# A change to a kernel

A Trainium2 kernel in raw Bass. Each change is traced through the code before it is run; then its result is given, and at the end why.

## The inputs

From the reference program:

~~~python
kernel_name = 'mk_gnn_resnorm_d2_gnn_r8_443f5c'
~~~

The reference program's inputs, by name, type and shape:

~~~text
x: float32 [12500, 128]
src: int32 [200000]
dst: int32 [200000]
edge_attr_16: float32 [200000, 16]
edge_type_9: int32 [200000]
L0_gnn_W_msg: float32 [128, 128]
L0_gnn_b_msg: float32 [128]
L0_gnn_edge_embed: float32 [9, 128]
L0_gnn_W_ih: float32 [384, 128]
L0_gnn_W_hh: float32 [384, 128]
L0_gnn_b_ih: float32 [384]
L0_gnn_b_hh: float32 [384]
L1_gnn_enc_w0: float32 [16, 128]
L1_gnn_enc_b0: float32 [128]
L1_gnn_w1_0: float32 [128, 256]
L1_gnn_b1_0: float32 [256]
L1_gnn_g0: float32 [256]
L1_gnn_be0: float32 [256]
L1_gnn_rm0: float32 [256]
L1_gnn_rv0: float32 [256]
L1_gnn_w2_0: float32 [256, 128]
L1_gnn_b2_0: float32 [128]
L1_gnn_enc_w: float32 [2, 16, 128]
L1_gnn_enc_b: float32 [2, 128]
L1_gnn_w1: float32 [2, 256, 256]
L1_gnn_b1: float32 [2, 256]
L1_gnn_g: float32 [2, 256]
L1_gnn_be: float32 [2, 256]
L1_gnn_rm: float32 [2, 256]
L1_gnn_rv: float32 [2, 256]
L1_gnn_w2: float32 [2, 256, 128]
L1_gnn_b2: float32 [2, 128]
~~~

## The kernel

This version passes the check below. Parts that the changes do not touch are left out, as marked.

~~~python
import concourse.bass as bass
from concourse import mybir
from concourse.alu_op_type import AluOpType as ALU
from contextlib import ExitStack
F32 = mybir.dt.float32
BF16 = mybir.dt.bfloat16
F16 = mybir.dt.float16
F32R = mybir.dt.float32r
U16 = mybir.dt.uint16
U8 = mybir.dt.uint8
I32 = mybir.dt.int32
ACT = mybir.ActivationFunctionType
X = mybir.AxisListType.X
P = 128
# ... lines 15 to 24 left out
GT = 4
GB = 7
NGR = NB // GB
J = 15
ND = NB * J
JX = J
XD = 4 * JX
QS0 = 16 * JX - 2
# ... lines 33 to 71 left out
NK = (NP + 511) // 512
class Sem:
    def __init__(self, sem):
        self.sem, self.total = sem, 0
    def inc(self, n=1):
        self.total += n
        return self.sem, n
class Later:
    def __init__(self, s, more=0):
        self.sem, self.base = s.sem, (s.base if isinstance(s, Later) else s.total) + more
class Window:
    def __init__(self, q, g0):
        self.q, self.g0 = q, g0
        self.dense = q < J
        self.lo = max(0, 64 * q - OFF_ROW)
        self.hi = 64 * q + 64 + OFF_ROW if self.dense else min(CP, 64 * q + 64 - OFF_ROW)
        self.n = self.hi - self.lo
        self.groups = self.n // GT
        self.fresh = q <= J
        self.end = min(C, 64 * q + 64 - OFF_ROW)
def windows():
    got, g0 = [], 0
    for q in range(25):
        got.append(Window(q, g0))
        g0 += got[-1].groups
    return got
WIN = windows()
NG = WIN[-1].g0 + WIN[-1].groups
HEAD = WIN[1].hi
CUTS = {0: [16, 36], 1: [36]}
class Piece:
    def __init__(self, w, a, b, n):
        self.w, self.a, self.b, self.n = w, a, b, n
        self.first, self.end = w.lo + a if w.dense else WIN[w.q - 1].end, min(w.lo + b, w.end)
def pieces():
    got = []
    for w in WIN:
        at = 0
        for b in CUTS.get(w.q, []) + [w.n]:
            got.append(Piece(w, at, b, len(got)))
            at = b
    return got
PIECES = pieces()
def ranked_beside(x, tile):
# ... lines 116 to 122 stand in the diff
HU = 13
def carries():
    on, n = [], 0
    for w in WIN:
        for i in range(w.groups):
            last = i == w.groups - 1 and (w.q + 1 >= 25 or WIN[w.q + 1].fresh)
            n += 0 if last else 1
            on.append((not last, n))
    return on
CARRY = carries()
class Unit:
    def __init__(self, j, u, c0):
        self.j, self.u, self.c0 = j, u, c0
        self.n = min(4, NB - 4 * u)
        self.pair = j // 2
        self.load = SG * self.pair + u
        self.half = 2 * self.pair + (u >= HU)
        self.at = 4 * (u % HU)
        self.first = j % 2 == 0
        self.turn = None
def units():
    got, c = [], 0
    for j in range(0, JX, 2):
        for u in range(SG):
            for k in range(j, min(j + 2, JX)):
                got.append(Unit(k, u, c))
                c += got[-1].n
    for s, x in enumerate(x for x in got if x.j < J):
        x.turn = s
    return got
UNITS = units()
TURNED = [x for x in UNITS if x.turn is not None]
CELLS = [(m, i) for m, x in enumerate(UNITS) for i in range(x.n)]
def last_unit(test):
    return max(m for m, x in enumerate(UNITS) if test(x))
def cells_to(m):
    return UNITS[m].c0 + UNITS[m].n
def pairs_to(m):
    return cells_to(m) // 2
NEA = (JX + 1) // 2 * 6
CUT_U = [0, 5, 9, HU, 17, 21, SG]
class Batch:
    def __init__(self, n, pair, u0, u1):
        self.n, self.pair, self.u0, self.u1 = n, pair, u0, u1
        self.half = 2 * pair + (u0 >= HU)
        self.at = 4 * (u0 - (HU if u0 >= HU else 0))
        self.w = min(4 * u1, NB) - 4 * u0
        self.js = min(2, JX - 2 * pair)
        self.start = next(m for m, x in enumerate(UNITS) if x.pair == pair and x.u == u0)
        high = max(self.start - 6, self.start - 2 * self.js * (u1 - u0) // 2, 0)
        mid = max(self.start - 4, high + 1) if n else 0
        self.steps = [high, mid + 1 if n else 0, mid, max(self.start - 1, mid + 3) if n else 0]
BATCH = [Batch(6 * p + i, p, a, b) for p in range((JX + 1) // 2) for i, (a, b) in enumerate(zip(CUT_U, CUT_U[1:]))]
def batch_of(x):
    return next(b for b in BATCH if b.pair == x.pair and b.u0 <= x.u < b.u1)
def batches_at(m, step):
# ... lines 179 to 187 stand in the diff
def beside():
    at, m, work = [], 0, 0
    for w in WIN:
        for i in range(w.groups):
            here = []
            if w.q > LAG:
                work += PACE / w.groups
            while m < len(UNITS) and work >= 3 and 2 * UNITS[m].pair + 1 <= w.q - LAG:
                work -= 3
                here.append(m)
                m += 1
            at.append(here)
    return at, list(range(m, len(UNITS)))
UNIT_AT, UNIT_REST = beside()
XAT = {6 + 2 * i: i for i in range(SG)}
def loaded(k):
    return 16 * sum(min(2, JX - 2 * (e // 2)) for e in range(k % 2, k + 1, 2))
def unit_turned(s):
    return 16 * (s // 2 + 1)
def tiles_in(q):
    return WIN[q].end - (WIN[q - 1].end if q else 0)
def scattered(q, part):
    return 16 * sum(1 for i in range(q % 3, q + 1, 3) for k in range(tiles_in(i)) if k // GT % 2 == part)
def scattered_to(q, quad):
    return (scattered(q - 3, quad % 2) if q >= 3 else 0) + 16 * GT * (quad // 2 + 1)
X_LOADS = [13, 12, 0, 0]
EDGE_LOADS = [13, 12]
def node_groups():
    by_counts, gathered = list(range(JX)), list(range(JX, SG))
    got = [by_counts.pop(0)]
    while by_counts or gathered:
        got += by_counts[:1] + gathered[:1]
        by_counts, gathered = by_counts[1:], gathered[1:]
    return got
class Nodes:
    def __init__(self, g, u, n0):
        self.g, self.u, self.n0, self.dense = g, u, n0, u < JX
        self.nb = 4 if u < SG - 1 else 2
        self.w = P * self.nb
NGRP, NODE = [], []
for _u in node_groups():
    NGRP.append(Nodes(len(NGRP), _u, len(NODE)))
    NODE += [(NGRP[-1], i) for i in range(NGRP[-1].nb)]
PLACE = {4 * x.u + i: x.n0 + i for x in NGRP for i in range(x.nb)}
def last_group(b):
    return min(4 * b + 5, NQ0 - 1)
def first_schedule():
    tiles, steps, base = [], [], -2
    for x in NGRP:
        at = 0 if x.u == 0 else QS0 if x.u == JX else 16 * x.u + 2
# ... lines 238 to 266 left out
        self.nb = self.w // P
# ... lines 268 to 308 left out
        self.sem, self.n = sem, 0
# ... lines 310 to 326 left out
        self.got = [Later(r, 16 * passes * slot_rows(i)) for i, r in enumerate(rows)]
        self.hot = sem(f"{name}_onehots")
        self.mm = sem(f"{name}_sums")
        self.add = sem(f"{name}_added")
# ... lines 331 to 344 left out
def general(nc, ctx, kept, used, gathers, x, dst, src, typ, ea, wmsgT, wihT, whhT, emb, bmsg, bih, bhh, encT, w1a, w1b, w2, pv, out):
    WM, WI, WH, EC, W1A, W1B, W2, MM, EB, PV, SCL, IOTA, DIF, TRI, IDN, ONE, V17, EP, ZER, FL, FW = kept.tensors
    PS = kept.banks
# ... lines 348 to 365 left out
    S_ = sb("S", [P, 4, GT, P])
# ... lines 367 to 509 left out
    def sort_vector(v, S, st):
# ... lines 511 to 575 left out
        for q in range(NG5):
# ... lines 577 to 584 left out
            v.tensor_reduce(RNK[k % 2][:, W5 * j:W5 * j + W5], PRD[q % 2], X, ALU.add).then_inc(st.sem.sem, 1)
# ... lines 586 to 600 left out
    def sort_tensor(t, S):
# ... lines 602 to 618 left out
        def add(to, rhs):
            return t.matmul(to, IDB[:], rhs, start=False, stop=True, skip_group_check=True)
        t.wait_ge(S.table.sem, S.table.base + 5)
        t.wait_ge(S.hot.sem, S.hot.base + W5)
        t.matmul(R, IDN[:], BASE[:, d, :].unsqueeze(1).broadcast_to([P, W5, NBIN]), start=True, stop=True,
                 skip_group_check=True)
# ... lines 625 to 732 left out
        for S in sorts:
# ... lines 734 to 814 left out
        for got in work:
# ... lines 816 to 818 left out
    def general_vector(v):
# ... lines 820 to 842 left out
        v.tensor_reduce(FW[:, 0:1], REL0[:, 0:C], X, ALU.max).then_inc(setup.sem, 1)
        v.tensor_reduce(FW[:, 1:2], REL0[:, 0:C], X, ALU.min).then_inc(setup.sem, 1)
# ... lines 845 to 914 left out
    def part1_scalar(s):
        s.wait_ge(scat_b.sem, scat_b.base + 16 * C)
        s.copy(BIG[32:41, NX:2 * NX], ZER[32:41, 0:1].broadcast_to([9, NX])).then_inc(cleared2.sem, 1)
        s.wait_ge(setup.sem, setup.base + SETUP_V17)
        s.copy(T17, V17[0:17, 2:3].broadcast_to([17, NP])).then_inc(cleared2.sem, 1)
# ... lines 920 to 923 left out
        def records(k):
# ... lines 925 to 928 left out
            s.copy(RECA[i][:, 0:u, 2:18], EAR[i][:, 0:u, :]).then_inc(rec_made.sem, 1)
            s.copy(RECA[i][:, 0:u, 0].bitcast(I32), DSTi[:, c0:c0 + u]).then_inc(rec_made.sem, 1)
            s.copy(RECA[i][:, 0:u, 1], RELS[:, c0:c0 + u]).then_inc(rec_made.sem, 1)
        records(0)
        made = 1
        for gr in range(NGR):
            sts = ST[gr % 2]
            for bi in range(GB):
# ... lines 937 to 942 left out
                s.copy(XMT[s2], PS[2 + s2][:, 0:2 * P]).then_inc(xmt_done.sem, 1)
# ... lines 944 to 954 left out
            for bi in range(GB):
                b = gr * GB + bi
                s.wait_ge(x1t_done.sem, x1t_done.base + b + 1)
                s.copy(AGG[:, b * P:(b + 1) * P], PS[bi % 2][:, 0:P]).then_inc(agg_set.sem, 1)
# ... lines 959 to 963 left out
    def general_scalar(s):
        s.wait_ge(setup.sem, setup.base + SETUP_ZER)
        s.copy(AGG, ZER[:, 0:1].broadcast_to([P, NX])).then_inc(cleared.sem, 1)
        s.copy(BIG[32:41, NX:2 * NX], ZER[32:41, 0:1].broadcast_to([9, NX])).then_inc(cleared.sem, 1)
# ... lines 968 to 974 left out
    def part2_scalar(s):
        for lay in range(3):
# ... lines 977 to 980 left out
            def chunk(i):
                s.wait_ge(ra_in[i % 3].sem, ra_in[i % 3].base + 16 * (i // 3 + 1))
                s.copy(IDXA[:, RC * i:RC * (i + 1)], RAR[i % 3][:, :, 0].bitcast(I32)).then_inc(ra_made.sem, 1)
                s.copy(RELA[:, RC * i:RC * (i + 1)], RAR[i % 3][:, :, 1]).then_inc(ra_made.sem, 1)
# ... lines 985 to 1017 left out
        for S in sorts:
# ... lines 1019 to 1061 left out
        for got in work:
# ... lines 1063 to 1264 left out
def program(nc, x, dst, src, typ, ea, wmsgT, wihT, whhT, emb, bmsg, bih, bhh, encT, w1a, w1b, w2, pv, out):
    ctx = ExitStack()
    with ctx:
# ... lines 1268 to 1280 left out
        ADd = nc.dram_tensor("x_sums", (P, 512 * JX), F32).ap()
# ... lines 1282 to 1311 left out
        PS = [ctx.enter_context(nc.psum_tensor(f"ps{i}", [P, 512], F32)) for i in range(8)]
# ... lines 1313 to 1339 left out
        MT = sb("MT", [P, 3, 1024], BF16, front)
# ... lines 1341 to 1381 left out
        EAS = [big(2 * 20 * 51 // 2).bitcast(BF16).rearrange("p (j c a k) -> p j c a k", j=2, a=3, k=17) for _ in range(2)]
        more = carve(WE)
        OHS = [t(GT * 66).bitcast(BF16).rearrange("p (c b) -> p c b", b=132) for t in (big, big, big, more)]
        OHD = [t(129).bitcast(BF16) for t in (big,) * 8 + (more,) * 4]
# ... lines 1386 to 1464 left out
        mt = sem("cells")
        mt_out = sem("cells_copied")
        mtb = sem("cells_widened")
        att_out = sem("cell_attr_sums_copied")
# ... lines 1469 to 1509 left out
        ea3 = sem("ea_low")
# ... lines 1511 to 1611 left out
        def window_places(v, x):
            w, at, sl = x.w, slice(x.a, x.b), slice(x.w.lo + x.a, x.w.lo + x.b)
            r, b = RNK[w.q % 2][:, at], B16[:, sl]
            t1, t2, t3 = (t[:, at] for t in TW)
            mk = MK[w.q % 2][:, at]
            v.wait_ge(dve.sem, dve.total)
            v.scalar_tensor_tensor(mk, r, float(128 if w.dense else 128 * K), mk, ALU.is_le, ALU.mult).then_inc(*dve.inc())
            ri, lo, hi = (i[:, at] for i in RI)
            v.scalar_tensor_tensor(t1, b, float(SKEW), r, ALU.mult, ALU.add).then_inc(*dve.inc())
            if not w.dense:
                v.tensor_scalar(hi, r, -1.0, None, ALU.add).then_inc(*dve.inc())
            v.wait_ge(dve.sem, dve.total)
            v.tensor_scalar(ri, t1, -1.0, None, ALU.add).then_inc(*dve.inc())
            if not w.dense:
                v.tensor_scalar(hi, hi, 7, None, ALU.logical_shift_right).then_inc(*dve.inc())
            v.wait_ge(dve.sem, dve.total)
            v.tensor_scalar(lo, ri, 127, None, ALU.bitwise_and).then_inc(*dve.inc())
            v.wait_ge(dve.sem, dve.total)
            v.scalar_tensor_tensor(t1, lo, float(NTQ), b if w.dense else hi, ALU.mult, ALU.add).then_inc(*dve.inc())
            if not w.dense:
                v.wait_ge(dve.sem, dve.total)
                v.scalar_tensor_tensor(t2, b, float(K), t1, ALU.mult, ALU.add).then_inc(*dve.inc())
            t2 = t1 if w.dense else t2
            v.wait_ge(dve.sem, dve.total)
            v.tensor_tensor(TW[1][:, at], t2, POSF[:, sl], ALU.subtract).then_inc(*dve.inc())
            v.wait_ge(dve.sem, dve.total)
            v.scalar_tensor_tensor(t3, TW[1][:, at], float(NB * w.q if w.dense else ND), mk, ALU.add, ALU.mult).then_inc(*dve.inc())
            v.wait_ge(dve.sem, dve.total)
            v.tensor_tensor(POSF[:, sl], POSF[:, sl], t3, ALU.add).then_inc(*dve.inc())
            v.wait_ge(dve.sem, dve.total)
            v.tensor_copy(POSI[:, x.first:x.end], POSF[:, x.first:x.end]).then_inc(*placed.inc())
        def rank_onehot(v, w, i):
            g = w.g0 + i
            if g >= 3:
                v.wait_ge(rank.sem, g - 2)
            for c in range(GT):
                at = GT * i + c
                got = v.tensor_scalar(OH[g % 3][:, c, :], IOTM[:, :, 0:NB // 7], KEY[w.q % 2][:, at:at + 1], None, ALU.is_equal)
            got.then_inc(*hot.inc())
        def cell_attrs_rest(v, b):
            mine = RECS[b.half % 2][:, 0:b.js, b.at:b.at + b.w, 2:19]
            v.wait_ge(ea1.sem, b.n + 1)
            v.tensor_tensor(mine, mine, EAS[b.n % 2][:, 0:b.js, 0:b.w, 0, :], ALU.subtract).then_inc(*ea1r.inc())
        def cell_attrs_low(v, b):
# ... lines 1656 to 1667 stand in the diff
                v.tensor_tensor(to, to, TAS[:, n % 2, 0:nb, :], ALU.add).then_inc(*dve.inc())
# ... lines 1669 to 1676 stand in the diff
                cell_attrs_low(v, b)
            if x.at == 0 and x.first:
                v.wait_ge(recs_in[k % 2].sem, loaded(k))
                if k >= 2:
                    v.wait_ge(ohd.sem, cells_to(last_unit(lambda y: y.half == k - 2)))
                w = 4 * HU if k % 2 == 0 else NB - 4 * HU
                js = min(2, JX - 2 * x.pair)
                to = RECS[k % 2][:, 0:js, 0:w, 0].bitcast(I32)
                odd, key = DSI[k % 2][:, 0:js, 0:w], DSK[k % 2][:, 0:js, 0:w]
                v.tensor_scalar(odd, to, 1, None, ALU.bitwise_and).then_inc(*dve.inc())
                v.tensor_scalar(key.bitcast(I32), to, 1, None, ALU.logical_shift_right).then_inc(*dve.inc())
                v.wait_ge(dve.sem, dve.total)
                v.tensor_scalar(DSW[k % 2][:, 0:js, 0:w], odd, 255.0, 1.0, ALU.mult, ALU.add).then_inc(*dve.inc())
                for j in range(js):
# ... lines 1691 to 1697 stand in the diff
            for i in range(x.n):
                c = x.c0 + i
                if c >= 12:
                    v.wait_ge(mt.sem, (c - 12) // 2 + 1)
                v.tensor_scalar(OHD[c % 12], I258[:, :, 0:86], DSK[k % 2][:, par, x.at + i:x.at + i + 1],
                                DSW[k % 2][:, par, x.at + i:x.at + i + 1], ALU.is_equal, ALU.mult).then_inc(*ohd.inc())
        def sort_vector(v):
            window_keys(v, WIN[0])
            rank_onehot(v, WIN[0], 0)
            rank_onehot(v, WIN[0], 1)
            for w in WIN:
                for i in range(w.groups):
                    g = w.g0 + i
                    if i == 2 and w.q < 24:
                        window_keys(v, WIN[w.q + 1])
                    if g - 1 in XAT:
                        x_rest(v, XAT[g - 1])
                    if g - 2 in XAT:
                        x_low(v, XAT[g - 2])
                    v.wait_ge(rank.sem, g + 1)
                    if CARRY[g][0]:
                        v.tensor_copy(CAR[:, g % 2, :], PS[g % 2][:, (GT - 1) * NB:GT * NB]).then_inc(*car.inc())
                    v.tensor_tensor(PRD[g % 2], PS[g % 2][:, 0:GT * NB].rearrange("p (c b) -> p c b", b=NB),
                                    OH[g % 3][:, :, :], ALU.mult).then_inc(*prod.inc())
                    if i + 2 < w.groups:
                        rank_onehot(v, w, i + 2)
                    elif w.q < 24:
                        rank_onehot(v, WIN[w.q + 1], i + 2 - w.groups)
# ... lines 1726 to 1731 stand in the diff
                    v.tensor_reduce(RNK[w.q % 2][:, GT * i:GT * i + GT], PRD[g % 2], X, ALU.add).then_inc(*dve.inc())
                    for x in PIECES:
                        if x.w is w and x.b == GT * (i + 1):
                            window_places(v, x)
# ... lines 1736 to 1746 stand in the diff
            v.tensor_tensor(BRR[:, 0:256], BRI[0:1, 0:256], BRH[0:1, 0:256], ALU.add).then_inc(*weights_dve.inc())
            v.tensor_copy(BRR[:, 256:384], BRI[0:1, 256:384]).then_inc(*weights_dve.inc())
            v.tensor_copy(BRR[:, 384:512], BRH[0:1, 256:384]).then_inc(*weights_dve.inc())
            v.memset(ECR, 0.0).then_inc(*dve.inc())
            v.wait_ge(dve.sem, dve.total)
            for i in range(2):
                for half in (0, 64):
                    v.tensor_copy(ECR[:, i, half:half + 34].rearrange("p (r k) -> p r k", r=2),
                                  EC[:, 17 * i + 17:17 * i + 34].unsqueeze(1).broadcast_to([P, 2, 17])).then_inc(*weights_dve.inc())
            v.wait_ge(weights_pe.sem, 2)
            mm = PS[6][0:98, :].rearrange("p (i n) -> p i n", i=2)
            v.tensor_copy(MMR[:], mm).then_inc(*weights_dve.inc())
            v.wait_ge(weights_dve.sem, 9)
            v.tensor_tensor(MMR[64:98, :, :], mm[64:98, :, :], MMR[64:98, :, :].bitcast(F32), ALU.subtract).then_inc(*weights_dve.inc())
            v.wait_ge(weights_pe.sem, 5)
            v.tensor_copy(WMT[:], PS[4][:, 0:P]).then_inc(*weights_dve.inc())
            v.tensor_copy(EBT[:, 0:9], PS[4][:, P:P + 9]).then_inc(*weights_dve.inc())
            v.tensor_copy(ECT[:], PS[4][0:17, 2 * P:3 * P]).then_inc(*weights_dve.inc())
            v.wait_ge(weights_pe.sem, 7)
            v.tensor_copy(WMI[:], PS[5][:, 0:384]).then_inc(*weights_dve.inc())
            v.memset(EBI[:], 0.0).then_inc(*dve.inc())
            v.wait_ge(dve.sem, dve.total)
            v.tensor_copy(EBI[0:9, 0:384], PS[3][0:9, 0:384]).then_inc(*weights_dve.inc())
            v.wait_ge(weights_act.sem, 3)
            for i in range(3):
                v.reciprocal(SCL[:, i, 0:2], SCL[:, i, 0:2]).then_inc(*dve.inc())
            v.wait_ge(dve.sem, dve.total)
            for i in range(3):
                v.tensor_tensor(SCL[:, i, 0:2], SCL[:, i, 0:2], PV[:, 11 * i:11 * i + 2], ALU.mult).then_inc(*dve.inc())
                v.tensor_tensor(SCL[:, i, 2:4], PV[:, 11 * i + 8:11 * i + 10], PV[:, 11 * i + 4:11 * i + 6],
                                ALU.subtract).then_inc(*dve.inc())
            v.wait_ge(dve.sem, dve.total)
            for i in range(3):
                v.tensor_tensor(SCL[:, i, 2:4], SCL[:, i, 2:4], SCL[:, i, 0:2], ALU.mult).then_inc(*dve.inc())
            v.wait_ge(dve.sem, dve.total)
            for i in range(3):
                v.tensor_tensor(SCL[:, i, 2:4], SCL[:, i, 2:4], PV[:, 11 * i + 2:11 * i + 4], ALU.add).then_inc(*weights_dve.inc())
        def q0_rows(v, n):
            x, i = NODE[n]
            b, row = 4 * x.u + i, SUMR[:, n % 2, :]
            if n >= 2:
                v.wait_ge(t4_done.sem, n - 1)
            if x.dense:
# ... lines 1790 to 1797 left out
            else:
                v.wait_ge(q0_sum.sem, GATHERED[last_group(b)] + 1)
                v.tensor_reduce(row[:, 0:P], PS[b % 3][:, 0:3 * P].rearrange("p (a f) -> p f a", a=3), X,
# ... lines 1801 to 1901 left out
        def attrs_low(v, k):
            v.wait_ge(ea2.sem, NEA + k + 1)
            v.tensor_tensor(EAP[:, k % 2, :, 2, :], ER[:, :, :], EAP[:, k % 2, :, 1, :], ALU.subtract).then_inc(*ea3.inc())
# ... lines 1905 to 1911 left out
        def rows_reduced(v, x, c):
# ... lines 1913 to 1917 left out
            if x.lay == 0:
                v.tensor_reduce(ROW[:, n % 2, P:P + 17], bank[:, 3 * P:XC].rearrange("p (r k) -> p k r", r=3), X,
                                ALU.add).then_inc(*dve.inc())
                v.tensor_reduce(ROW[:, n % 2, 0:P], bank[:, 0:3 * P].rearrange("p (a f) -> p f a", a=3), X,
# ... lines 1922 to 1925 left out
            v.tensor_reduce(ROW[:, n % 2, 0:P], bank[:, 0:3 * P].rearrange("p (a f) -> p f a", a=3), X,
                            ALU.add).then_inc(*row_red.inc())
        hot_so_far = [0]
        def layer_vector(v, k):
# ... lines 1930 to 2038 left out
            if k == SG + 2:
                v.wait_ge(t17_done.sem, 2 * SG)
                v.tensor_reduce(FW[:, 4:5], NCNT[:, :], X, ALU.add).then_inc(*dve.inc())
                v.wait_ge(dve.sem, dve.total)
                v.tensor_reduce(CNT[:, SG:SG + 1], CNT[:, 0:SG], X, ALU.add).then_inc(*flags.inc())
        def quick_vector(v):
            setup_vector(v)
            sort_vector(v)
            weights_vector(v)
            first_vector(v)
            for i in range(2):
                v.wait_ge(x1_out[i].sem, stored(SG - 1 - i))
                v.wait_ge(pc_out[i].sem, stored(SG - 1 - i))
                v.wait_ge(xt_out[i].sem, stored(SG - 1 - i))
            for k in range(3 * SG + 1):
                layer_vector(v, k)
            v.wait_ge(fin_done.sem, NB)
            v.wait_ge(flags.sem, 3)
            v.sem_inc(*done.inc())
        def records_scalar(s, w):
            q, a = w.q, WIN[w.q - 1].end if w.q else 0
            n = w.end - a
            if q == 2:
                s.wait_ge(idx_in.sem, 48)
                s.wait_ge(consts.sem, CONST_ALL + 1)
            s.wait_ge(ea_in[q % 2].sem, 16 * (q // 2 + 1))
            if q >= 3:
                for part in range(2):
                    s.wait_ge(scat[q % 3][part].sem, scattered(q - 3, part))
            s.copy(RECA[q % 3][:, 0:n, 2:18], EAR[q % 2][:, 0:n, :]).then_inc(*rec_made.inc())
            s.copy(RECA[q % 3][:, 0:n, 0].bitcast(I32), DSTi[:, a:w.end]).then_inc(*rec_made.inc())
            s.copy(RECA[q % 3][:, 0:n, 1], RELS[:, a:w.end]).then_inc(*rec_made.inc())
        def cell_attrs_high(s, b):
            s.wait_ge(recs_in[b.half % 2].sem, loaded(b.half))
            if b.n >= 2:
                s.wait_ge(mt.sem, pairs_to(BATCH[b.n - 1].start - 1))
            s.copy(EAS[b.n % 2][:, 0:b.js, 0:b.w, 0, :], RECS[b.half % 2][:, 0:b.js, b.at:b.at + b.w, 2:19]).then_inc(*ea1.inc())
        def cell_attrs_mid(s, b):
            s.wait_ge(ea1r.sem, b.n + 1)
            s.copy(EAS[b.n % 2][:, 0:b.js, 0:b.w, 1, :], RECS[b.half % 2][:, 0:b.js, b.at:b.at + b.w, 2:19]).then_inc(*ea2.inc())
        def cells_scalar(s, m):
            x = UNITS[m]
            p0 = x.c0 // 2
            for b in batches_at(m, 0):
                cell_attrs_high(s, b)
            for b in batches_at(m, 2):
                cell_attrs_mid(s, b)
            if m >= 3 and UNITS[m - 3].turn is not None:
# ... lines 2087 to 2093 stand in the diff
                s.copy(MTB[:, m % 3, 1024 * i:1024 * (i + 1)], MT[:, m % 3, 512 * i:512 * (i + 1)].bitcast(U8)).then_inc(*mtb.inc())
            if x.u == 0 and x.first and x.pair:
                for j in range(x.j - 2, x.j):
                    sums_scalar(s, j)
        def sums_scalar(s, j):
            s.wait_ge(xd.sem, last_unit(lambda y: y.j == j) + 1)
            if j >= 2:
                s.wait_ge(ad_out[j % 2].sem, 16 * (j // 2))
            s.copy(XT[:, j % 2, :], PS[6 + j % 2][:, :]).then_inc(*acc_out.inc())
        def x_high(s, i):
            s.wait_ge(x_in[i % 2].sem, 16 * (i // 2 + 1))
            if i >= 2:
                s.wait_ge(xp_out[i % 2].sem, 16 * (i // 2))
            n = 4 if i < SG - 1 else 2
            s.copy(PC[:, i % 2, 0:n, 0, :], Y[:, i % 2, 0:n, :]).then_inc(*part1.inc())
        def x_mid(s, i):
            s.wait_ge(rest1.sem, i + 1)
            n = 4 if i < SG - 1 else 2
            s.copy(PC[:, i % 2, 0:n, 1, :], RT[:, 0:n, :]).then_inc(*part2.inc())
        def sort_scalar(s):
            s.wait_ge(consts.sem, CONST_ALL)
            for i in range(3):
                s.copy(RECA[i][:, :, 18:20], ONE[:, 0:1].unsqueeze(2).broadcast_to([P, 64, 2])).then_inc(*rec_made.inc())
            records_scalar(s, WIN[0])
            for w in WIN:
                if w.q == LAG:
                    s.wait_ge(nulls.sem, 16 * NULLS_FIRST)
                    s.wait_ge(nulls_rest.sem, 16 * (TRASH // 49 - NULLS_FIRST))
                    s.wait_ge(flags.sem, 1)
                for i in range(w.groups):
                    g = w.g0 + i
                    if i == 6 and w.q < 24:
                        records_scalar(s, WIN[w.q + 1])
                    if g in XAT:
                        x_high(s, XAT[g])
                    if g - 1 in XAT:
                        x_mid(s, XAT[g - 1])
                    for m in UNIT_AT[g]:
                        cells_scalar(s, m)
            for m in UNIT_REST:
                cells_scalar(s, m)
            for j in range((JX - 1) // 2 * 2, JX):
                sums_scalar(s, j)
        def index_scalar(s, i):
            s.wait_ge(recx_in[i % 2].sem, 16 * (i // 2 + 1))
            s.activation(IDXA[:, IX * i:IX * (i + 1)], RECX[i % 2][:, :, 0].bitcast(I32), ACT.Copy, bias=-512.0 * J).then_inc(*idx_made.inc())
            s.copy(RELA[:, IX * i:IX * (i + 1)], RECX[i % 2][:, :, 1]).then_inc(*idx_made.inc())
        def node_scalar(s, step, n):
            s2 = n % 2
            if step == "turn":
# ... lines 2144 to 2146 left out
                s.copy(T10[0:10, s2, :], PS[3][0:10, 2 * P:3 * P])
                w = P if NODE[n][0].dense else 2 * P
                s.copy(XMT[:, s2, 0:w], PS[3][:, 0:w]).then_inc(*xmt_done.inc())
# ... lines 2150 to 2160 left out
            if step == "high":
# ... lines 2162 to 2165 left out
                s.copy((PCR if x.dense else PC)[:, s2, 0:x.nb, 0, :], Y[:, s2, 0:x.nb, :]).then_inc(*part1.inc())
            if step == "rest":
# ... lines 2168 to 2170 left out
                s.copy(XT[:, s2, 0:NGRP[n].w], PS[4][:, 0:NGRP[n].w]).then_inc(*xt_done.inc())
            if step == "mid" and not NGRP[n].dense:
                s.wait_ge(rest1.sem, SG + x1_by_parts(n))
                s.copy(PC[:, s2, 0:NGRP[n].nb, 1, :], RT[:, 0:NGRP[n].nb, :]).then_inc(*part2.inc())
# ... lines 2175 to 2183 left out
        def row_attrs_scalar(s, r):
# ... lines 2185 to 2187 left out
            s.wait_ge(ea3.sem, NEA + x.k + 1)
            if r >= LR:
                s.wait_ge(row_sum.sem, r - LR + 1)
            s.copy(GL[:, r % LR, 0:n, 3 * P:XC], EAP[:, x.k % 2, at:at + n, :, :].rearrange("p c r k -> p c (r k)")).then_inc(*row_attr.inc())
        def widen_scalar(s, g):
# ... lines 2193 to 2196 left out
            s.copy(MSR[:, g % RM, :, 0:w].rearrange("p t (c s) -> p t c s", s=P),
                   MSB[:, i % MR, 0:4 * w].rearrange("p (c h s t) -> p h t c s", h=2, s=P, t=2)[:, g % 2]).then_inc(*mtb.inc())
        def attrs_high(s, e):
# ... lines 2200 to 2202 left out
            s.copy(EAP[:, e % 2, :, 0, :], RECL[:, e % 2, :, 2:19]).then_inc(*ea1.inc())
        def attrs_mid(s, e):
            s.wait_ge(ea1r.sem, NEA + e + 1)
            s.copy(EAP[:, e % 2, :, 1, :], ER[:, :, :]).then_inc(*ea2.inc())
        def layer_scalar(s, k):
# ... lines 2208 to 2212 left out
            def attr_turned():
# ... lines 2214 to 2221 left out
                s.copy(TP[:, before % 2, 0, 0:wb], T17[:, before % 2, 0:wb]).then_inc(*t17_done.inc())
# ... lines 2223 to 2238 left out
            def high():
# ... lines 2240 to 2243 left out
                s.copy(to[:, before % 2, 0:nb, 0, :], PS[6][:, 0:wb].rearrange("p (d c) -> p d c", c=P)).then_inc(*lp1.inc())
            def mid():
                s.wait_ge(lr1.sem, before + 1)
                s.copy(PCL[:, before % 2, 0:nb, 1, :], RL[:, 0:nb, :]).then_inc(*lp2.inc())
# ... lines 2248 to 2275 left out
                if k + 1 < SG and q == 7:
                    attrs_mid(s, k + 1)
                if k < SG:
                    for i in range(x.groups):
                        r = x.group0 + i + LEAD
                        if r < QL and q == max(2 * ROW_AT[i] + 1, 0 if r < x.group0 + x.groups else 12):
                            row_attrs_scalar(s, r)
                if not k:
                    continue
                for i in range(2):
                    if q == at.hidden[i]:
                        hidden(i)
                if q == at.result:
                    result()
                if not fin and q == at.high:
                    high()
                if not fin and q == at.mid and not GRP[before].dense:
                    mid()
                if fin and q == at.low:
                    deviation()
        def quick_scalar(s):
            sort_scalar(s)
            first_scalar(s)
            for k in range(3 * SG + 1):
                layer_scalar(s, k)
            s.wait_ge(dev_done.sem, SG)
            s.sem_inc(*done.inc())
        def ranks_tensor(t, w, i):
            g = w.g0 + i
            r = PS[g % 2][:, 0:GT * NB].rearrange("p (c b) -> p c b", b=NB)
            oh = OH[g % 3]
            t.wait_ge(hot.sem, g + 1)
            if g >= 2:
                t.wait_ge(prod.sem, g - 1)
            fresh = i == 0 and w.fresh
            t.matmul(r, TRIH, oh[:, :, :], start=True, stop=False, skip_group_check=True)
            for c in range(GT - 1):
                got = t.matmul(r[:, c + 1:GT, :], ONEH, oh[:, c, :].unsqueeze(1).broadcast_to([P, GT - 1 - c, NB]),
                               start=False, stop=fresh and c == GT - 2, skip_group_check=True)
            if not fresh:
                t.wait_ge(car.sem, CARRY[g - 1][1])
                got = t.matmul(r, SELH, CAR[:, (g - 1) % 2, :].unsqueeze(1).broadcast_to([P, GT, NB]),
                               start=False, stop=True, skip_group_check=True)
            got.then_inc(*rank.inc())
# ... lines 2320 to 2345 stand in the diff
            t.wait_ge(mtb.sem, c // 2 + 1)
            if i == 0:
                t.wait_ge(xps_in[x.load % 3].sem, 16 * (x.load // 3 + 1))
            if 4 * x.u + i == 0 and x.j >= 2:
                t.wait_ge(acc_out.sem, x.j - 1)
            for part in range(3):
                got = t.matmul(PS[6 + x.j % 2][:, :], XPS[:, x.load % 3, i, part, :], MTB[:, m % 3, 512 * i:512 * (i + 1)],
                               start=4 * x.u + i + part == 0, stop=4 * x.u + i + part == NB + 1)
            if i == x.n - 1:
                got.then_inc(*xd.inc())
        def sort_tensor(t):
            t.wait_ge(consts.sem, CONST_ALL)
            ranks_tensor(t, WIN[0], 0)
            for w in WIN:
                for i in range(w.groups):
                    g = w.g0 + i
                    if i + 1 < w.groups:
                        ranks_tensor(t, w, i + 1)
                    elif w.q < 24:
                        ranks_tensor(t, WIN[w.q + 1], 0)
                    for m in UNIT_AT[g]:
                        cells_tensor(t, m)
            for m in UNIT_REST:
                cells_tensor(t, m)
            for c in range(len(CELLS) - CLAG, len(CELLS)):
                sums_tensor(t, c)
        def weights_tensor(t):
            t.wait_ge(w_in.sem, 192)
            t.wait_ge(weights_dve.sem, 8)
            t.wait_ge(mt_out.sem, len(CELLS) // 2)
            t.wait_ge(att_out.sem, attr_sums(len(UNITS) - 1))
            t.wait_ge(acc_out.sem, JX)
            t.wait_ge(car.sem, CARRY[-1][1])
            for i in range(2):
                t.matmul(PS[6][0:98, 256 * i:256 * i + 256], ECR[:, i, :], W1B[:, i, :], start=i == 0, stop=True,
                         skip_group_check=True).then_inc(*weights_pe.inc())
            t.transpose(PS[4][:, 0:P], WM[:], IDN[:]).then_inc(*weights_pe.inc())
            t.transpose(PS[4][:, P:P + 9], EB[0:9, 0, :], IDN[0:9, 0:9]).then_inc(*weights_pe.inc())
            t.transpose(PS[4][0:17, 2 * P:3 * P], EC[:, 0:17], IDN[:]).then_inc(*weights_pe.inc())
            t.wait_ge(weights_dve.sem, 12)
            t.matmul(PS[5][:, 0:384], WMT[:], WI[:], start=True, stop=True).then_inc(*weights_pe.inc())
            t.matmul(PS[3][0:9, 0:384], EBT[:, 0:9], WI[:], start=True, stop=True).then_inc(*weights_pe.inc())
        def node_tensor(t, step, n):
            s2 = n % 2
# ... lines 2390 to 2420 left out
        def first_counted(t, q):
            n, r, k, at = tiles_of(q, C), q % DR, (q + 2) // 4, (q + 2) % 4
            t.wait_ge(q0_hot.sem, 2 * (COUNTED[q] + 1))
            if q == 0:
                for i in range(2):
                    t.matmul(PS[5][:, 256 * i:256 * (i + 1)], PADX[:, 0:P], PADX[:, 0:256], start=True, stop=False, skip_group_check=True)
            if at == 0 and k >= 2:
                t.wait_ge(q0_row.sem, rows_summed(PLACE[k - 2]))
            for half, b in ((0, k - 1), (1, k)):
                if 0 <= b < XD:
                    for i in range(n):
                        got = t.matmul(PS[5][:, 9 * (b % TC):9 * (b % TC) + 9], SXD[:, r, i, P * half:P * (half + 1)], OTD[:, r, i, 0:9],
                                       start=False, stop=q == 4 * b + 5 and i == n - 1, skip_group_check=True)
            got.then_inc(*q0_sum.inc())
        def first_gathered(t, q):
# ... lines 2436 to 2440 left out
            for half, b in ((0, k - 1), (1, k)):
                if XD <= b < NB:
                    for i in range(n):
                        got = t.matmul(PS[b % 3][:, 0:393], SX[:, r, i, P * half:P * (half + 1)], XG[:, r, i, 0:393],
                                       start=q == 4 * b - 2 and i == 0, stop=q == last_group(b) and i == n - 1, skip_group_check=True)
# ... lines 2446 to 2462 left out
        def turn_tensor(t, x, c):
# ... lines 2464 to 2475 left out
            t.matmul(PS[x.k % 2][:, P * c:P * (c + 1)], ROW[:, n % 2, 0:P], IDN[:], start=False, stop=True,
                     skip_group_check=True).then_inc(*turned.inc())
# ... lines 2478 to 2505 left out
        def encoded_tensor(t, before):
            t.wait_ge(t17_done.sem, 2 * before + 1)
            t.matmul(PS[before % 2][:, 0:GRP[before].w], ECT[:], T17[:, before % 2, 0:GRP[before].w], start=False, stop=True,
                     skip_group_check=True).then_inc(*enc_mm.inc())
        def rows_tensor(t, x, g):
# ... lines 2511 to 2519 left out
            for i in range(TS[at]):
                got = t.matmul(bank[:, 0:w], SL[:, r % LR, i, :], GL[:, r % LR, i, 0:w], start=at + i == 0,
                               stop=at == 1 and i == TS[1] - 1, skip_group_check=True)
# ... lines 2523 to 2528 left out
        def layer_tensor(t, k):
# ... lines 2530 to 2536 left out
            first = 1 <= k <= SG
# ... lines 2538 to 2540 left out
            for d in range(BD):
# ... lines 2542 to 2546 left out
                for part in range(2):
                    got = t.matmul(bank[:, 0:w], HP[:, d, part, :], MSR[:, g % RM, d % 2, 0:w], start=d + part == 0,
                                   stop=lay > 0 and d + part == BD, skip_group_check=True)
# ... lines 2550 to 2554 left out
                if first and d == ENC:
# ... lines 2556 to 2574 left out
        def quick_gpsimd(g):
# ... lines 2576 to 2583 left out
            for x in PIECES:
                q, a = x.w.q, WIN[x.w.q - 1].end if x.w.q else 0
                if q == NULLS_FIRST // 2 and x.first == a:
# ... lines 2587 to 2589 left out
                for c in range(x.first, x.end):
                    quad = (c - a) // GT
                    if q < 24 and (c - x.first) % GT == 0 and ranked_beside(x, c) > x.w.g0 + x.b // GT:
# ... lines 2593 to 2639 left out
        def cell_records_sync(y, k):
            first = k // 2 * 2
            if k % 2 == 0:
                for q in range(max(0, first - 1), first + 3):
# ... lines 2644 to 2648 left out
            for j in range(first, min(first + 2, JX)):
# ... lines 2650 to 2663 left out
        def cells_sync(y, m):
            x = UNITS[m]
# ... lines 2666 to 2670 left out
            if x.first:
                if x.u == 4:
                    cell_records_sync(y, 2 * x.pair + 1)
                if x.u == 18 and 2 * x.pair + 2 < JX:
                    cell_records_sync(y, 2 * x.pair + 2)
                if x.u == 1 and x.pair:
# ... lines 2677 to 2681 left out
            y.wait_ge(mt_out.sem, pairs_to(m))
            if s >= 4:
                y.wait_ge(m_out[s % 4].sem, 16 * (s // 4))
            y.dma_start(MST[s % 4][:, 0:2 * x.n, :], MT[:, m % 3, 0:256 * x.n], transpose=True).then_inc(*turn_out[s % 2].inc(16))
# ... lines 2686 to 2703 left out
        def sort_sync(y):
# ... lines 2705 to 2732 left out
            for j in range((JX - 1) // 2 * 2, JX):
# ... lines 2734 to 2747 left out
        def node_sync(y, step, n):
            s2 = n % 2
            if step == "sum":
# ... lines 2751 to 2756 left out
                if x.dense and i == 0 and x.u and x.u + 1 < JX:
# ... lines 2758 to 2778 left out
        def first_sync(y):
# ... lines 2780 to 2787 left out
            for i in range(2):
                y.wait_ge(ad_out[i].sem, 16 * len(range(i, JX, 2)))
# ... lines 2790 to 2863 left out
        def layers_sync(y):
            last = J * SG * 3
# ... lines 2866 to 2879 left out
            for k in range(3 * SG):
# ... lines 2881 to 2886 left out
                for ch in range(J):
                    i = J * k + ch + MR
                    if i < last:
# ... lines 2890 to 2992 left out
~~~

## The check

Each version is built for the chip and then run in the instruction-level simulator with its race detector on. The run must end, and the outputs must be finite and agree with the reference within bounds. A version can fail by a data race, a semaphore race, a deadlock, NaN or inf, wrong values, a read of memory that it has not written, or a refusal by the build. The simulator fills memory that was never written with NaN and refuses most reads of bytes that still belong to an earlier tile.

## Change 1, to the kernel above

~~~diff
--- before.py
+++ after.py
@@ -116,7 +116,7 @@
     w = x.w if x.b < x.w.n else WIN[x.w.q + 1]
     return x.w.g0 + x.b // GT + (tile - x.first) // GT * w.groups // 16 - 1
 NULLS_FIRST = 4
-PAIR = [2, 3]
+PAIR = [2, 3, 5]
 LAG = 3
 PACE = 54
 CLAG = 8
@@ -179,9 +179,11 @@
     return [b for b in BATCH if b.steps[step] == m]
 def attr_sums(m):
     return sum(1 for x in UNITS[:m + 1] if x.j == min(2 * x.pair + 1, JX - 1))
-def sums_after(m):
-    return [(y, UNITS[y].u, UNITS[y].pair, attr_sums(y) - 1) for y in range(max(m - 4, 0), min(m, len(UNITS)))
-            if UNITS[y].j == min(2 * UNITS[y].pair + 1, JX - 1) and y + (4 if UNITS[y].j % 2 else 3) == m]
+def summed_with(m):
+    return m if UNITS[m].j == min(2 * UNITS[m].pair + 1, JX - 1) else m + 1
+def sums_before(m):
+    y = m - 1
+    return [y] if m and UNITS[y].j == min(2 * UNITS[y].pair + 1, JX - 1) else []
 BLOCKS_AT = {last_unit(lambda x: x.load == k - 3) + 2: k for k in range(3, UNITS[-1].load + 1)}
 def units_ahead(m):
     return range(min(3, len(UNITS))) if m == 0 else [m + 2] if m + 2 < len(UNITS) else []
@@ -1656,12 +1658,13 @@
             v.wait_ge(ea2.sem, b.n + 1)
             v.tensor_tensor(EAS[b.n % 2][:, 0:b.js, 0:b.w, 2, :], RECS[b.half % 2][:, 0:b.js, b.at:b.at + b.w, 2:19],
                             EAS[b.n % 2][:, 0:b.js, 0:b.w, 1, :], ALU.subtract).then_inc(*ea3.inc())
-        def cell_attr_sums(v, m, u, pair, n):
+        def cell_attr_sums(v, m):
+            u, pair, n = UNITS[m].u, UNITS[m].pair, attr_sums(m) - 1
             nb = min(4, NB - 4 * u)
             to = ACS[:, 4 * u:4 * u + nb, :]
             v.wait_ge(mt.sem, pairs_to(m))
             v.tensor_reduce(TAS[:, n % 2, 0:nb, :] if pair else to,
-                            PS[4 + n % 2][:, 0:51 * nb].rearrange("p (i r k) -> p i k r", r=3, k=17), X,
+                            PS[4][:, 0:51 * nb].rearrange("p (i r k) -> p i k r", r=3, k=17), X,
                             ALU.add).then_inc(*att_out.inc())
             if pair:
                 v.wait_ge(att_out.sem, n + 1)
@@ -1669,8 +1672,6 @@
         def cells_vector(v, m):
             x = UNITS[m]
             k, par = x.half, x.j % 2
-            for y, u, pair, n in sums_after(m):
-                cell_attr_sums(v, y, u, pair, n)
             for b in batches_at(m, 1):
                 cell_attrs_rest(v, b)
             for b in batches_at(m, 3):
@@ -1691,7 +1692,7 @@
                     v.tensor_scalar(key[:, j, :], key[:, j, :].bitcast(I32), float(-256 * (2 * x.pair + j)), None, ALU.add).then_inc(*dve.inc())
                 v.wait_ge(dve.sem, dve.total)
             if m >= 4:
-                v.wait_ge(mt.sem, pairs_to(m - 4))
+                v.wait_ge(mt.sem, pairs_to(summed_with(m - 4)))
             for i in range(x.n):
                 got = v.tensor_scalar(OHS[m % 4][:, i, :], I132[:, :, 0:44], RECS[k % 2][:, par, x.at + i, 1:2], None, ALU.is_equal)
             got.then_inc(*ohs.inc())
@@ -1726,6 +1727,8 @@
                     if w.q == 0 and 1 <= i < 7:
                         keys_vector(v, i - 1)
                     for m in UNIT_AT[g]:
+                        for y in sums_before(m):
+                            cell_attr_sums(v, y)
                         for ahead in units_ahead(m):
                             cells_vector(v, ahead)
                     v.wait_ge(prod.sem, g + 1)
@@ -1736,11 +1739,11 @@
                 if w.q == 1:
                     order_vector(v)
             for m in UNIT_REST:
+                for y in sums_before(m):
+                    cell_attr_sums(v, y)
                 for ahead in units_ahead(m):
                     cells_vector(v, ahead)
-            for m in range(len(UNITS), len(UNITS) + 4):
-                for y, u, pair, n in sums_after(m):
-                    cell_attr_sums(v, y, u, pair, n)
+            cell_attr_sums(v, len(UNITS) - 1)
         def weights_vector(v):
             v.wait_ge(w_in.sem, 192)
             v.tensor_tensor(EB[0:9, 0, :], EB[0:9, 0, :], EB[0:9, 1, :], ALU.add).then_inc(*weights_dve.inc())
@@ -2087,7 +2090,7 @@
                 s.wait_ge(turn_out[UNITS[m - 3].turn % 2].sem, unit_turned(UNITS[m - 3].turn))
             for i in range(x.n // 2):
                 s.wait_ge(mt.sem, p0 + i + 1)
-                s.copy(MT[:, m % 3, 512 * i:512 * (i + 1)].bitcast(U16), PS[PAIR[(p0 + i) % 2]][:, :]).then_inc(*mt_out.inc())
+                s.copy(MT[:, m % 3, 512 * i:512 * (i + 1)].bitcast(U16), PS[PAIR[(p0 + i) % 3]][:, :]).then_inc(*mt_out.inc())
                 if i == 0 and m >= 3:
                     s.wait_ge(xd.sem, m - 2)
                 s.wait_ge(mt_out.sem, p0 + i + 1)
@@ -2320,26 +2323,31 @@
         def cells_tensor(t, m):
             x = UNITS[m]
             t.wait_ge(ohs.sem, m + 1)
-            b = batch_of(x)
             last = x.j == min(2 * x.pair + 1, JX - 1)
-            n = attr_sums(m) - (1 if last else 0)
-            t.wait_ge(ea3.sem, b.n + 1)
-            if x.first and n >= 2:
-                t.wait_ge(att_out.sem, n - 1)
             for i in range(x.n):
                 c = x.c0 + i
-                t.matmul(PS[4 + n % 2][:, 51 * i:51 * (i + 1)], OHS[m % 4][:, i, 0:P],
-                               EAS[b.n % 2][:, x.j % 2, 4 * (x.u - b.u0) + i, :, :].rearrange("p a k -> p (a k)"),
-                               start=x.first and i == 0, stop=last and i == x.n - 1, skip_group_check=True)
+                if last and i == x.n - 1:
+                    cell_attrs_tensor(t, m)
                 t.wait_ge(ohd.sem, c + 1)
-                if c % 2 == 0 and c >= 4:
-                    t.wait_ge(mt_out.sem, c // 2 - 1)
-                got = t.matmul(PS[PAIR[c // 2 % 2]][:, 256 * (c % 2):256 * (c % 2 + 1)], OHS[m % 4][:, i, 0:P], OHD[c % 12][:, 0:256],
+                if c % 2 == 0 and c >= 6:
+                    t.wait_ge(mt_out.sem, c // 2 - 2)
+                got = t.matmul(PS[PAIR[c // 2 % 3]][:, 256 * (c % 2):256 * (c % 2 + 1)], OHS[m % 4][:, i, 0:P], OHD[c % 12][:, 0:256],
                                start=True, stop=True, skip_group_check=True)
                 if c % 2:
                     got.then_inc(*mt.inc())
                 if c >= CLAG:
                     sums_tensor(t, c - CLAG)
+        def cell_attrs_tensor(t, m):
+            x, n = UNITS[m], attr_sums(m) - 1
+            b = batch_of(x)
+            t.wait_ge(ea3.sem, b.n + 1)
+            if n:
+                t.wait_ge(att_out.sem, n)
+            for y in range(m if x.first else m - 1, m + 1):
+                for i in range(x.n):
+                    t.matmul(PS[4][:, 51 * i:51 * (i + 1)], OHS[y % 4][:, i, 0:P],
+                             EAS[b.n % 2][:, UNITS[y].j % 2, 4 * (x.u - b.u0) + i, :, :].rearrange("p a k -> p (a k)"),
+                             start=UNITS[y].first and i == 0, stop=y == m and i == x.n - 1, skip_group_check=True)
         def sums_tensor(t, c):
             m, i = CELLS[c]
             x = UNITS[m]
~~~

### Trace

1. Hunks in order.
- `PAIR = [2, 3, 5]`: the cell matmuls rotate over three banks; PS[5] joins.
- `sums_after` replaced by `summed_with(m)` (the pair's last unit at the same u) and `sums_before(m)`.
- `cell_attr_sums` takes only m and always reads PS[4]; semaphores mt, att_out.
- `cells_vector` loses the sums calls; the OHS reuse wait becomes `pairs_to(summed_with(m - 4))`.
- `sort_vector` calls `cell_attr_sums(v, m-1)` before `cells_vector(v, m+2)`, and once for the final unit.
- `cells_scalar` reads `PS[PAIR[(p0 + i) % 3]]`.
- `cells_tensor`: attribute matmuls move to `cell_attrs_tensor`, issued before the last cell of a last unit; the mt_out wait becomes `c // 2 - 2` for c >= 6.

2. Numbers. NB is left out; `stop=... == NB + 1` over 3 parts and SG groups with a last of 2 give NB = 4·SG − 2, and CUT_U ending 21, SG with HU = 13 points to SG = 25, NB = 98 (consistent with `NB // 7` and GB = 7). JX = 15: pairs 0..6 have two units per u (m = 50·pair + 2u + j%2), pair 7 has one (m = 350..374, each both first and last). x.n is 4, or 2 at u = 24, so `pairs_to(m)` is always met by the unit's final matmul.

3. Bank rotation. Pair p = c//2 writes PAIR[p % 3]. p = 0,1,2 write banks 2,3,5 with no wait; p = 3 (c = 6) waits `mt_out >= 1`, the copy of p = 0 out of bank 2. p = 100 waits 98 copies, through p = 97, and 97 % 3 = 100 % 3. The scalar side uses the same index after `mt >= p0 + i + 1`. PS[5] no longer holds attribute sums. Its later writer in `weights_tensor` stands behind `t.wait_ge(mt_out.sem, len(CELLS) // 2)`, which covers the last copy.

4. PS[4] alone. For last unit m with n = attr_sums(m) − 1, TensorE waits `att_out >= n`: the reduce of group n − 1 is complete. m = 1: n = 0, no wait; m = 3: n = 1. The reduce waits `mt >= pairs_to(m)`, incremented by the final cell matmul, issued after the attribute matmuls; the Trainium skill, "TensorE: Matmul & The Clock Gate", states matmuls complete in program order. `start` is set only on y = first, i = 0; it clears the bank's bits, i = 1..3 overwrite, and the second unit's four matmuls accumulate. No other group opens in bank 4 between them. In pair 7 the range is y = m only. The sums are right.

5. Deadlock through att_out? VectorE order at m: sums(m−1), cells(m+2). TensorE unit m (odd) needs att_out from sums(m−2), issued at vector step m−1, needing only mt of unit m−2. In pair 7, unit m needs sums(m−1), issued at step m, needing unit m−1 done. Units in UNIT_AT[g] on TensorE follow `ranks_tensor` for g+1, which needs hot of g+1 and car of g, both issued on VectorE before the unit loop. No cycle. The total att_out count is attr_sums(374) = 200: 199 from `sums_before`, one from the tail call.

6. TAS and ACS. The add reading `TAS[n % 2]` increments dve; the next write of that slot is reduce n+2, at about the same same-engine spacing as before, and the sums call between waits `att_out` for reduce n+1, which VectorE issues after that add. The ACS read-modify-write recurs 25 sums later, with `v.wait_ge(dve.sem, dve.total)` at each `x.at == 0 and x.first` between.

7. OHS reuse. Unit m writes OHS[m % 4], last read by the matmuls of unit `summed_with(m-4)`. m = 4: waits pairs_to(1) = 4; m = 5: same. Unit 1 needs OHS 0,1, OHD cells 0..7 and ea3 of batch 0, all issued earlier. m = 354: unit 350 is last, waits pairs_to(350). Covered.

8. EAS reuse: are the delayed reads still ordered before the overwrite? `cell_attrs_high` writes EAS[b.n % 2] plane 0 after `mt >= pairs_to(BATCH[b.n - 1].start - 1)`, the last unit of batch n−2, always a last unit, whose final matmul follows its attribute matmuls. Plane 1 follows ea1r and plane 2 follows ea2, both downstream of that write. Covered.

9. ea3 cycle? Batch 1: start 10, high = max(4, 10−8, 0) = 4, mid = 6, steps [4, 7, 6, 9]. Scalar unit 4 runs high; vector cells(7), issued at step 5, needs ea1 from scalar unit 4, which follows scalar unit 3 needing TensorE unit 3. TensorE unit 3 needs sums(1) at step 2. Scalar unit 6 mid needs ea1r from cells(7); cells(9) low needs ea2 from scalar unit 6. The ea3 wait on TensorE now comes later than before, at unit 11. Batch 43 (pair 7): start 355, high 351, mid 352, steps [351, 353, 352, 355]. cells(355) at step 353 needs scalar unit 352's start, so TensorE unit 351, needing sums(350) at step 351. No cycle.

10. The removed wait `t.wait_ge(ea3.sem, b.n + 1)` at each unit's start: what else did it order? RECS overwrite by sync is gated in left-out lines. mt increments of a first unit no longer imply ea3 of its batch. `cell_records_sync` at u = 4 loads half 2·pair+1 over the previous pair's second half, at u = 18 the next first half. Their last attribute reads (batch at u 21 of the previous pair, batch at u 9) are covered by ea3 waits many units earlier, so any mt or ohd wait on the half's last unit still implies them.

11. OHD reuse. cells(m) waits `mt >= (c − 12)//2 + 1`, reaching into unit m−3. In pair 7, cells(m+2) at step m needs unit m−1 finished, needing sums(m−2) at step m−1. At u = 24 boundaries: units 48, 49 hold cells 192–193, 194–195; cells(51) covers 200–203, needing cells up to 191 (unit 47). cells(350) covers from c0 = 1372, needing up to 1363, earlier units. No cycle.

12. MT and MTB. The scalar MT write waits only on turn_out of unit m−3; the earlier widen read of that slot is on the same engine, and xd >= m−2 implies mtb completed for unit m−3 at i = 0 only after the first MT copy. TensorE pair p0+i finishing implies `sums_tensor` up to c−8 issued, which waited mtb through unit m−3 (cells c0−5 and lower for full units): for c = c0+1 the earlier calls reach c0−8, pair covering c0−8..c0−7, and unit m−3 ends at c0−9. Near the short units the margin is narrower, but that chain does not depend on the changed lines. `sums_tensor` at c−8 needs mtb of pair p−4, which does not depend on later TensorE work.

13. Weighing. No fault found: bank rotation, PS[4], OHS and EAS each close on a printed wait. The riskiest new access is the attribute matmul reading OHS[(m−1) % 4] one unit late, closed by `v.wait_ge(mt.sem, pairs_to(summed_with(m - 4)))`. The residual risk lies in left-out sync waits and other early uses of PS[5]. The version is expected to pass.

Verdict before the run: it passes the check (chance of passing: 80 in 100).

### Result

The version passed the check. It also gave the right result on a Trainium2 chip.

## Why change 1 passed

A near version failed with a data race:

~~~text
PsumBankConflict: PSUM bank conflict (core 0): DVE READ(ps4) and the earlier PE WRITE(ps4) both use PSUM bank 4, partitions 0-31, and nothing orders them: the earlier instruction is PE instruction #442 and engine DVE is only synchronized with PE instructions through #426.
Prior Instruction I-35469 :  PE Matmult out=[dt.float32@ps4_set+409:[[512, 128], [1, 51]]] in=[dt.bfloat16@BIG2_set+42495:[[50688, 128], [1, 51]], dt.bfloat16@BIG2_set+47670:[[50688, 128], [1, 128]]] start_tensor_calc=False stop_tensor_calc=False tile_size=(128, 128) tile_position=(0, 0) 
[cut]
~~~

From that version to this one (the hunks that bear on the fault; 5 others are left out):

~~~diff
--- before.py
+++ after.py
@@ -1657,10 +1659,11 @@
             v.tensor_tensor(EAS[b.n % 2][:, 0:b.js, 0:b.w, 2, :], RECS[b.half % 2][:, 0:b.js, b.at:b.at + b.w, 2:19],
                             EAS[b.n % 2][:, 0:b.js, 0:b.w, 1, :], ALU.subtract).then_inc(*ea3.inc())
-        def cell_attr_sums(v, m, u, pair, n):
+        def cell_attr_sums(v, m):
+            u, pair, n = UNITS[m].u, UNITS[m].pair, attr_sums(m) - 1
             nb = min(4, NB - 4 * u)
             to = ACS[:, 4 * u:4 * u + nb, :]
             v.wait_ge(mt.sem, pairs_to(m))
             v.tensor_reduce(TAS[:, n % 2, 0:nb, :] if pair else to,
-                            PS[4][:, 256 * (n % 2):256 * (n % 2) + 51 * nb].rearrange("p (i r k) -> p i k r", r=3, k=17), X,
+                            PS[4][:, 0:51 * nb].rearrange("p (i r k) -> p i k r", r=3, k=17), X,
                             ALU.add).then_inc(*att_out.inc())
             if pair:
@@ -2321,15 +2324,9 @@
             x = UNITS[m]
             t.wait_ge(ohs.sem, m + 1)
-            b = batch_of(x)
             last = x.j == min(2 * x.pair + 1, JX - 1)
-            n = attr_sums(m) - (1 if last else 0)
-            t.wait_ge(ea3.sem, b.n + 1)
-            if x.first and n >= 2:
-                t.wait_ge(att_out.sem, n - 1)
             for i in range(x.n):
                 c = x.c0 + i
-                t.matmul(PS[4][:, 256 * (n % 2) + 51 * i:256 * (n % 2) + 51 * (i + 1)], OHS[m % 4][:, i, 0:P],
-                               EAS[b.n % 2][:, x.j % 2, 4 * (x.u - b.u0) + i, :, :].rearrange("p a k -> p (a k)"),
-                               start=x.first and i == 0, stop=last and i == x.n - 1, skip_group_check=True)
+                if last and i == x.n - 1:
+                    cell_attrs_tensor(t, m)
                 t.wait_ge(ohd.sem, c + 1)
                 if c % 2 == 0 and c >= 6:
@@ -2341,4 +2338,15 @@
                 if c >= CLAG:
                     sums_tensor(t, c - CLAG)
+        def cell_attrs_tensor(t, m):
+            x, n = UNITS[m], attr_sums(m) - 1
+            b = batch_of(x)
+            t.wait_ge(ea3.sem, b.n + 1)
+            if n:
+                t.wait_ge(att_out.sem, n)
+            for y in range(m if x.first else m - 1, m + 1):
+                for i in range(x.n):
+                    t.matmul(PS[4][:, 51 * i:51 * (i + 1)], OHS[y % 4][:, i, 0:P],
+                             EAS[b.n % 2][:, UNITS[y].j % 2, 4 * (x.u - b.u0) + i, :, :].rearrange("p a k -> p (a k)"),
+                             start=UNITS[y].first and i == 0, stop=y == m and i == x.n - 1, skip_group_check=True)
         def sums_tensor(t, c):
             m, i = CELLS[c]
~~~

The tightest place is PS[4], which now holds every attribute-sum group after PS[5] went to `PAIR`. The deciding rule comes from the Trainium skill, "PSUM — Partial Sum Buffer": two engines must not use one bank and quadrant at once, even at different columns. The message applies the same rule.

Two waits keep TensorE and VectorE in turn. `t.wait_ge(att_out.sem, n)` in `cell_attrs_tensor` holds group n until the reduce of group n − 1 is complete. `v.wait_ge(mt.sem, pairs_to(m))` holds the reduce until the unit's last cell matmul, which is issued after the attribute matmuls, and matmuls complete in program order.

The near version alternated halves of one bank, `256 * (n % 2) + 51 * i`, and waited only `att_out.sem, n - 1`. That lets group n be written while group n − 1 is read. The message's `ps4_set+409` is 256 + 51·3: an odd group, i = 3, 51 columns, no start flag. The DVE read is likely the `tensor_reduce` of the even group before it. The same `n - 1` wait stood in the original kernel, where `PS[4 + n % 2]` put neighbouring groups in different banks. The near version on a chip: not run.

The trace in hindsight. Step 4 decided it with `att_out >= n` and the mt wait. Step 13 ranked the late OHS read as riskiest, while the near version failed at PS[4].

Step 12 has two false phrases. "cells c0−5 and lower": unit m−3 covers c0−12 to c0−9. "waits only on turn_out": the MT copy also waits `mt.sem, p0 + i + 1`.

Step 2 inferred NB = 98 and SG = 25 from printed lines that use them, since the constants themselves are left out. Step 10 rested on left-out sync waits, and step 6 closed TAS on the `att_out` wait, not on the spacing "as before". The pass settles those left-out waits and other early uses of PS[5] for the check, and the chip run gave the right result.

To carry over. When a change frees a PSUM bank by folding two alternating accumulators into one, check that the matmul for group n waits for the read of group n − 1. Disjoint columns of one bank and quadrant do not separate two engines.
